# Transformer block chain with four attentions, two expert layers, one feed-forward

A Trainium2 kernel in raw Bass, and a series of changes to it. Each change is traced through the code, then its result is given.

The phases in `order` run one after another, and within an attention every engine walks the same step list in the same order, with the middle batches in a `Fori` loop. In an attention, projections pass through the single PSUM tensor `misc`, whose uses are numbered and handed over by `misc_filled` and `misc_drained`. Queries and keys are split into three parts in `qp` and `kp`, stored by the sync queue to `q_scr` and `k_scr`, and loaded back rearranged into `Qst` and `Kst`, one half per batch parity. VectorE reduces the scores to negated maxima, which travel through `misc` and `mrow` into extra rows of `Qst`. The expert and feed-forward phases work in four blocks of 512 rows, with rings of eight hidden and gated tiles. Ordering across engines and DMAs is by semaphore counts, most of them computed from batch, group, slot, tile, block or `misc` use numbers.

## The inputs

The reference program's inputs, by name, type and shape:

~~~text
x: float32 [8, 256, 128]
ctx_1024: float32 [8, 512, 128]
g_xattn: float32 [2]
g_ffn: float32 [2]
L0_xattn_Wq: float32 [128, 128]
L0_xattn_bq: float32 [128]
L0_xattn_Wk: float32 [128, 128]
L0_xattn_bk: float32 [128]
L0_xattn_Wv: float32 [128, 128]
L0_xattn_bv: float32 [128]
L0_xattn_Wo: float32 [128, 128]
L0_xattn_bo: float32 [128]
L0_ffn_gate_w: float32 [8, 128]
L0_ffn_gate_b: float32 [8]
L0_ffn_w1: float32 [8, 512, 128]
L0_ffn_b1: float32 [8, 512]
L0_ffn_w2: float32 [8, 128, 512]
L0_ffn_b2: float32 [8, 128]
L1_xattn_sa_wq: float32 [128, 128]
L1_xattn_sa_bq: float32 [128]
L1_xattn_sa_wk: float32 [128, 128]
L1_xattn_sa_bk: float32 [128]
L1_xattn_sa_wv: float32 [128, 128]
L1_xattn_sa_bv: float32 [128]
L1_xattn_ln1_g: float32 [128]
L1_xattn_ln1_b: float32 [128]
L1_xattn_ca_wq: float32 [128, 128]
L1_xattn_ca_bq: float32 [128]
L1_xattn_ca_wk: float32 [128, 128]
L1_xattn_ca_bk: float32 [128]
L1_xattn_ca_wv: float32 [128, 128]
L1_xattn_ca_bv: float32 [128]
L1_xattn_ln2_g: float32 [128]
L1_xattn_ln2_b: float32 [128]
L1_xattn_fc1_w: float32 [128, 512]
L1_xattn_fc1_b: float32 [512]
L1_xattn_fc2_w: float32 [512, 128]
L1_xattn_fc2_b: float32 [128]
L1_xattn_ln3_g: float32 [128]
L1_xattn_ln3_b: float32 [128]
L1_ffn_g1: float32 [128]
L1_ffn_g2: float32 [128]
L1_ffn_wq: float32 [128, 128]
L1_ffn_wk: float32 [128, 32]
L1_ffn_wv: float32 [128, 32]
L1_ffn_wo: float32 [128, 128]
L1_ffn_gate: float32 [128, 4]
L1_ffn_w1: float32 [4, 128, 384]
L1_ffn_w2: float32 [4, 384, 128]
L1_ffn_w3: float32 [4, 128, 384]
~~~

## The kernel

This version passes the check below. Parts that the changes do not touch are left out, as marked.

~~~python
from contextlib import ExitStack
import numpy as np
import concourse.bass as bass
import concourse.mybir as mybir
from concourse.alu_op_type import AluOpType as ALU
F32 = mybir.dt.float32
BF16 = mybir.dt.bfloat16
ACT = mybir.ActivationFunctionType
AX = mybir.AxisListType
P = 128
D = 128
B = 8
SQ = 256
QT = SQ // P
SC = 512
HEADS = 16
HD = D // HEADS
PARTS = 3
ROWS = PARTS * PARTS * HD
MROW = 96
KROWS = MROW + PARTS
GH = 4
NG = HEADS // GH
VW = 32
SCALE = float(HD) ** -0.5
RING = 8
BIG = -1.0e30
E0, H0 = 8, 512
E1, H1 = 4, 384
HF = 512
BLK = 512
NBLK = B * SQ // BLK
BT = BLK // P
EPS = 1e-5
EPS_RMS = 1.1920928955078125e-07
class Lin:
    def __init__(self, k, m=0):
        self.k, self.m = k, m
    def __add__(self, o):
        return Lin(self.k + o.k, self.m + o.m) if isinstance(o, Lin) else Lin(self.k + o, self.m)
    def __sub__(self, o):
        return self + (-o)
    def __mul__(self, c):
        return Lin(self.k * c, self.m * c)
    def half(self):
        return Lin(self.k // 2, self.m // 2)
    def odd(self):
        return self.k % 2
    def on(self, j):
        return self.k if j is None or self.m == 0 else j * self.m + self.k
class Att:
    def __init__(self, n, name, keys, own_kv, rope, wo, tail):
        self.n, self.name, self.keys, self.own_kv, self.rope, self.wo, self.tail = n, name, keys, own_kv, rope, wo, tail
        self.kt = keys // P
        self.slots = HEADS * self.kt * SQ // 1024
        self.hps = HEADS // self.slots
        self.gs = self.slots // NG
ATTS = [
    Att(0, "att0", SC, False, False, True, "gate"),
    Att(1, "att1", SQ, True, False, False, "affine"),
    Att(2, "att2", SC, False, False, False, "affine"),
    Att(3, "att3", SQ, True, True, True, "rms"),
]
SLOT0 = [sum(a.slots for a in ATTS[:n]) * B for n in range(4)]
IN0 = [sum((1 if a.own_kv else 2) for a in ATTS[:n]) * 16 * B // 2 for n in range(4)]
def att_steps(a, misc0):
    gs, sl = a.gs, a.slots
    segs = []
    count = [misc0]
    def number(steps, iters):
        uses = sum(s[3] for s in steps)
        out = []
        for kind, b, arg, use in steps:
            out.append((kind, b, arg, Lin(count[0], uses if iters else 0) if use else None))
            count[0] += use
        if iters:
            count[0] += uses * (iters - 1)
        segs.append((iters, out))
    def s_units(b, s, out, u):
        out.append(("S", b, (s, u), 0))
        if u == 1 and s % gs == gs - 1:
            out.append(("maxsplit", b, s // gs, 0))
    def project(b):
        return [("q", b, None, 1), ("k", b, None, 1)]
    def output(b):
        it = {6: [("ctx", b, 0, 1)], 7: [("ctx", b, 1, 1)], 15: [("nT", b, None, 1)]}
        if a.wo:
            it[8] = [("aT", b, None, 1)]
            it[11] = [("proj", b, None, 1)]
            it[14] = [("apply", b, None, 0)]
        else:
            it[8] = [("resid", b, None, 0)]
            it[12] = [("apply", b, None, 0)]
        return it
    def body(b, first, left):
        items = {p: [] for p in range(16)}
        def put(p, *steps):
            items[p] += list(steps)
        put(1, ("maxT", b, 1, 1))
        if left >= 2:
            put(2, ("q", b + 2, None, 1), ("qsplit", b + 2, None, 0))
            put(4, ("k", b + 2, None, 1), ("ksplit", b + 2, 0, 0))
            if a.kt > 2:
                put(9, ("ksplit", b + 2, 1, 0))
        put(5, ("maxT", b, 2, 1))
        if not first:
            for p, st in output(b - 1).items():
                put(p, *st)
            put(15, ("store", b - 1, None, 0))
        put(9, ("maxT", b, 3, 1))
        if left >= 1:
            put(10, ("v", b + 1, None, 1))
            put(13, ("maxT", b + 1, 0, 1))
        out = []
        if left >= 1:
            out.append(("loadqk", b + 1, None, 0))
        if not first:
            out.append(("loadres", b - 1, None, 0))
        for s in range(sl):
            out.append(("E", b, s, 0))
            t = s + 2 * gs
            lead = (b, t) if t < sl else (b + 1, t - sl)
            has = t < sl or left >= 1
            if has:
                s_units(*lead, out, 0)
            per = 16 // sl
            out += items[per * s]
            if s >= gs or not first:
                out.append(("AV", b if s >= gs else b - 1, ((s // gs - 1) % NG, s % gs), 0))
            if has:
                s_units(*lead, out, 1)
            if per == 2:
                out += items[per * s + 1]
        if left >= 3:
            out.append(("loadin", b + 3, None, 0))
        return out
    pre = [("loadin", Lin(b), None, 0) for b in range(2)]
    for b in range(2):
        pre += project(Lin(b)) + [("qsplit", Lin(b), None, 0), ("ksplit", Lin(b), 0, 0)]
        if a.kt > 2:
            pre.append(("ksplit", Lin(b), 1, 0))
        if b == 0:
            pre += [("loadqk", Lin(0), None, 0), ("v", Lin(0), None, 1), ("loadin", Lin(2), None, 0)]
            for s in range(2 * gs):
                for u in range(2):
                    s_units(Lin(0), s, pre, u)
    pre.append(("maxT", Lin(0), 0, 1))
    number(pre, None)
    number(body(Lin(0), True, 7), None)
    iters = (B - 4) // 2
# ... lines 151 to 160 left out
def program(nc, dram, outs):
    es = ExitStack()
    with es:
        def sb(name, shape, dt=F32):
            return es.enter_context(nc.sbuf_tensor(name, shape, dt))
        def sem(name):
            return es.enter_context(nc.semaphore(name))
        def scratch(name, shape, dt=F32):
            return nc.dram_tensor(name, shape, dt, kind="Internal").ap()
        T = B * SQ
# ... lines 171 to 175 left out
        RES = {"att0": ("x", "x1"), "att1": ("z", "y1"), "att2": ("y1", "y2"), "att3": ("z4", "u")}
        NEXT = {"att0": "moe0", "att1": "att2", "att2": "ffn", "att3": "moe1"}
        e_ps = es.enter_context(nc.psum_tensor("e_ps", [P, 2, 1024], F32))
        s_ps = es.enter_context(nc.psum_tensor("s_ps", [P, 2, 512], F32))
        av_ps = es.enter_context(nc.psum_tensor("av_ps", [P, 512], F32))
        misc = es.enter_context(nc.psum_tensor("misc", [P, 512], F32))
# ... lines 182 to 185 left out
        WI = {n: i for i, n in enumerate(("att0_q", "att0_k", "att0_v", "att0_o", "att1_q", "att1_k", "att1_v",
# ... lines 187 to 189 left out
        VI = {n: i for i, n in enumerate(("att0_bo", "att0_bv", "att1_bv", "att2_bv", "att1_g", "att1_b",
                                          "att2_g", "att2_b", "ffn_g", "ffn_b", "g1", "att3_g"))}
        cols = sb("cols", [P, 8])
        CI = {n: i for i, n in enumerate(("att0_q", "att0_k", "att1_q", "att1_k", "att2_q", "att2_k", "fc2_b"))}
# ... lines 194 to 196 left out
        GI = {"att0": 0, "ffn": 1, "moe0": 2, "moe1": 3}
# ... lines 198 to 225 left out
        OT = sb("OT", [P, 2, NG, SQ])
# ... lines 227 to 306 left out
        y_filled = sem("y_filled")
        y_ready = sem("y_ready")
        plan = []
        misc_at = 0
        stored_at = 0
        fstat_at = fnorm_at = fload_at = 0
        hid_at = mask_at = ga_at = gate_at = yb_at = 0
        order = ["norm0", "att0", "moe0", "att1", "att2", "ffn", "att3", "moe1"]
        atts = {a.name: a for a in ATTS}
        for name in order:
            ph = {"name": name, "misc": misc_at, "stored": stored_at}
            if name in atts:
                ph["att"] = atts[name]
                ph["segs"], misc_at = att_steps(atts[name], misc_at)
                stored_at += 2 * 16 * B // 2
            else:
                ph.update(fstat=fstat_at, fnorm=fnorm_at, fload=fload_at, hid=hid_at, mask=mask_at,
                          ga=ga_at, gate=gate_at, y=yb_at)
                misc_at += NBLK * {"norm0": 1, "moe0": 4, "ffn": 2, "moe1": 3}[name]
                stored_at += 16 * NBLK // 2 * {"norm0": 1, "moe0": 3, "ffn": 3, "moe1": 1}[name]
                fload_at += 16 * NBLK // 2 * {"norm0": 1, "moe0": 2, "ffn": 3, "moe1": 3}[name]
                fstat_at += NBLK * {"norm0": 1, "moe0": 1, "ffn": 3, "moe1": 0}[name]
                fnorm_at += NBLK * {"norm0": 1, "moe0": 1, "ffn": 1, "moe1": 0}[name]
                hid_at += NBLK * {"norm0": 0, "moe0": E0 * 4, "ffn": 4, "moe1": E1 * 3}[name]
                ga_at += NBLK * {"norm0": 0, "moe0": E0 * 4, "ffn": 0, "moe1": E1 * 3}[name]
                mask_at += NBLK * {"norm0": 0, "moe0": E0, "ffn": 0, "moe1": E1}[name]
                gate_at += NBLK * {"norm0": 0, "moe0": 1, "ffn": 0, "moe1": 1}[name]
                yb_at += NBLK * (name != "norm0")
            plan.append(ph)
        FF = {
            "norm0": dict(misc=1, loads=1, stats=1, norm=1, stores=1),
# ... lines 338 to 343 left out
        CONSTS = 16 * 6
        WEIGHTS = 16 * (16 + 11)
        WEIGHTS2 = WEIGHTS + 16 * 5
        STORED0 = [next(p["stored"] for p in plan if p["name"] == a.name) for a in ATTS]
        V_USE = {}
        for ph in plan:
            if "att" in ph:
                for iters, steps in ph["segs"]:
                    for st in steps:
                        if st[0] == "v":
                            V_USE[(ph["name"], st[1].k, st[1].m)] = st[3]
        def v_made(a, b):
            if (a.name, b.k, b.m) in V_USE:
                return V_USE[(a.name, b.k, b.m)] + 1
            base = V_USE[(a.name, 2, 2)]
            return Lin(base.k + (b.k - 2) * (base.m // 2) + 1, base.m if b.m else 0)
        def tail_misc(ph, i):
            return FF_ORDER[ph["name"]].index(("nT", i))
        block = es.enter_context(nc.Block())
        def batch_no(a, b):
            return b + B * a.n
        def group_no(a, b, g):
            return (b + B * a.n) * NG + g
        def slot_no(a, b, s):
            return b * a.slots + (SLOT0[a.n] + s)
        def in_count(a, b):
            per = 16 if a.own_kv else 32
            return b.half() * per + (IN0[a.n] + per)
        def value(eng, c, j):
            return c.on(j) if j is None or c.m == 0 else eng.snap(c.on(j))
        def run_att(eng, ph, step_fn):
            for iters, steps in ph["segs"]:
                if iters:
                    with eng.Fori(0, iters) as j:
                        for st in steps:
                            step_fn(ph["att"], st[0], st[1], st[2], st[3], j)
                else:
                    for st in steps:
                        step_fn(ph["att"], st[0], st[1], st[2], st[3], None)
        @block.sync
        def _(sp):
            n_const = [0]
            def const(dst, src):
                sp.dma_start(dst, src).then_inc(const_loaded, 16)
                n_const[0] += 1
            def weight(dst, src):
                sp.dma_start(dst, src).then_inc(weights_loaded, 16)
            const(ident[:, :], dram["ident"])
            const(mask_f[:, :, :], dram["masks"])
            const(gates[:, 0:2], dram["g_xattn"].partition_broadcast(P))
            const(gates[:, 2:4], dram["g_ffn"].partition_broadcast(P))
            const(cols[:, :], dram["cols"])
            const(sel_f[:, :, :], dram["sel"])
            assert n_const[0] * 16 == CONSTS
            def load_block(ph, i):
                name, f = ph["name"], FF[ph["name"]]
                par = i % 2
                if i >= 2:
                    sp.wait_ge(out_stored[par], ph["stored"] + 16 * f["stores"] * (i // 2))
                if name != "norm0":
                    sp.dma_start(fin[:, par, :], feat[name][:, i * BLK:(i + 1) * BLK]).then_inc(f_loaded[par], 16)
                blk = slice(i * BLK, (i + 1) * BLK)
                for dst, src in {"norm0": [(fres, "x")], "moe0": [(fres, "x1")], "ffn": [(fres, "y2"), (fres2, "x2")],
                                 "moe1": [(fres, "u"), (fres2, "x3")]}[name]:
                    sp.dma_start(dst[:, par, :, :], rows[src][blk, :].rearrange("(t p) d -> p t d", p=P)) \
                        .then_inc(f_loaded[par], 16)
            def store_block(ph, i):
                name, f, par = ph["name"], FF[ph["name"]], i % 2
                blk = slice(i * BLK, (i + 1) * BLK)
                if f["norm"]:
                    sp.wait_ge(misc_drained, ph["misc"] + tail_misc(ph, i) + 1)
                    nxt = {"norm0": "att0", "moe0": "att1", "ffn": "att3"}[name]
                    sp.dma_start(feat[nxt][:, blk], fT[:, :]).then_inc(out_stored[par], 16)
                else:
                    sp.wait_ge(y_ready, ph["y"] + i + 1)
                    sp.wait_ge(f_norm, 3 * NBLK + i + 1)
                for src, dst in {"norm0": [], "moe0": [(ft1, "x2"), (ft2, "z")], "ffn": [(ft2, "x3"), (ft3, "z4")],
                                 "moe1": [(ft1, "out")]}[name]:
                    sp.dma_start(rows[dst][blk, :].rearrange("(t p) d -> p t d", p=P), src[:, :, :]) \
                        .then_inc(out_stored[par], 16)
            def att_step(a, kind, b, arg, m, j):
                n = batch_no(a, b)
                par = b.odd()
                if kind == "loadin":
                    at = value(sp, b, j)
                    if b.m or b.k >= 2:
                        sp.wait_ge(misc_filled, v_made(a, b - 2).on(j))
                    src = feat[a.name].rearrange("p (b c) -> b p c", c=SQ)
                    sp.dma_start(inT[:, par, :], src[at]).then_inc(in_loaded[par], 16)
                    if not a.own_kv:
                        sp.dma_start(ctxT[:, par, :], dram["ctxT"][at]).then_inc(in_loaded[par], 16)
                elif kind == "qsplit":
                    before = value(sp, n.half() * 96, j)
                    sp.wait_ge(q_split, (n + 1).on(j))
                    if n.m or n.k >= 2:
                        sp.wait_ge(qk_loaded[par], before)
                    sp.dma_start(q_scr[par].rearrange("t p c -> p t c"), qp[:, :, :]).then_inc(q_stored[par], 16)
                elif kind == "ksplit" and arg == a.kt // 2 - 1:
                    sp.wait_ge(k_split, (n + 1).on(j))
                    dst = k_scr[par].rearrange("t p c -> p t c")[:, :, 0:a.keys]
                    sp.dma_start(dst[:, 0:3, :], kp[:, :, 0:a.keys]).then_inc(k_stored[par], 16)
                    sp.dma_start(dst[:, 3:5, :], kp[:, 0:2, 0:a.keys]).then_inc(k_stored[par], 16)
                elif kind == "loadqk":
                    stored_q = value(sp, (n.half() + 1) * 16, j)
                    stored_k = value(sp, (n.half() + 1) * 32, j)
                    if b.m or b.k >= 2:
                        used = value(sp, slot_no(a, b - 1, 0), j)
                        sp.wait_ge(e_filled, used)
                    sp.wait_ge(q_stored[par], stored_q)
                    q_src = q_scr[par].rearrange("t (d h) c -> (t d) h c", h=HEADS)
                    k_src = k_scr[par].rearrange("t (d h) c -> (t d) h c", h=HEADS)
                    w = PARTS * HD
                    for r in range(PARTS):
                        sp.dma_start(Qst[w * r:w * r + w, par, :, :], q_src).then_inc(qk_loaded[par], 16)
                    sp.wait_ge(k_stored[par], stored_k)
                    for r in range(PARTS):
                        sp.dma_start(Kst[w * r:w * r + w, par, :, 0:a.keys],
                                     k_src[HD * r:HD * r + w, :, 0:a.keys]).then_inc(qk_loaded[par], 16)
                elif kind == "maxT":
                    sp.wait_ge(misc_drained, (m + 1).on(j))
                    sp.dma_start(Qst[MROW:MROW + PARTS, par, GH * arg:GH * arg + GH, :], mrow[:, arg % 2, :]) \
                        .then_inc(rows_landed[arg % 2], 16)
                elif kind == "loadres":
                    src = rows[RES[a.name][0]].rearrange("(b t p) d -> b p t d", p=P, t=QT)
                    sp.dma_start(res[:, par, :, :], src[b.on(j)]).then_inc(res_loaded[par], 16)
                elif kind == "nT":
                    at = value(sp, b, j)
                    sp.wait_ge(misc_drained, (m + 1).on(j))
                    dst = rows[RES[a.name][1]].rearrange("(b t p) d -> b p t d", p=P, t=QT)
                    own = newres if a.tail != "affine" else normed
                    sp.dma_start(dst[at], own[:, par, :, :]).then_inc(out_stored[par], 16)
                    dst = feat[NEXT[a.name]].rearrange("p (b c) -> b p c", c=SQ)
                    sp.dma_start(dst[at], nT[:, :]).then_inc(out_stored[par], 16)
            for ph in plan:
                if ph["stored"]:
                    sp.wait_ge(out_stored[0], ph["stored"])
                    sp.wait_ge(out_stored[1], ph["stored"])
                if ph["name"] == "norm0":
                    load_block(ph, 0)
# ... lines 483 to 509 left out
                else:
                    load_block(ph, 0)
                    load_block(ph, 1)
                    for i in range(NBLK):
                        store_block(ph, i)
                        if i + 2 < NBLK:
                            load_block(ph, i + 2)
            sp.wait_ge(out_stored[0], plan[-1]["stored"] + 16 * NBLK // 2)
            sp.wait_ge(out_stored[1], plan[-1]["stored"] + 16 * NBLK // 2)
        @block.gpsimd
        def _(po):
# ... lines 521 to 527 left out
            def split(src, parts, r, c0, c1, sem_in, count, j):
                po.drain()
                po.wait_ge(sem_in, count)
                po.tensor_tensor(r[:, c0:c1], src[:, c0:c1], parts[:, 0, c0:c1], ALU.subtract)
                po.drain()
                po.tensor_copy(parts[:, 1, c0:c1], r[:, c0:c1])
                po.drain()
                return po.tensor_tensor(parts[:, 2, c0:c1], r[:, c0:c1], parts[:, 1, c0:c1], ALU.subtract)
# ... lines 536 to 564 left out
            def rsqrt(t, how):
                if how == 2:
                    po.tensor_tensor(rin[:, 0:t], mv[:, 0:t, 0], mv[:, 0:t, 0], ALU.mult)
                    po.drain()
                    po.tensor_tensor(rin[:, 0:t], rin[:, 0:t], mv[:, 0:t, 1], ALU.add)
                    po.drain()
                    po.tensor_tensor(rin[:, 0:t], rin[:, 0:t], epss[:, 1, 0:t], ALU.add)
                else:
                    po.tensor_tensor(rin[:, 0:t], mv[:, 0:t, 1], epss[:, 0, 0:t], ALU.add)
                po.drain()
                return po.tensor_tensor(rstd[:, 0:t], rin[:, 0:t], nhalf[:, 0:t], ALU.pow)
# ... lines 576 to 587 left out
        def _(act):
# ... lines 589 to 592 left out
            act.activation(identb[:, :], ident[:, :], ACT.Copy)
            act.activation(qbias[:, :], cols[:, :], ACT.Copy, scale=SCALE).then_inc(consts_made, 1)
            act.wait_ge(consts_made, 1)
            act.wait_ge(weights_loaded, WEIGHTS)
            def att_step(a, kind, b, arg, m, j):
# ... lines 598 to 607 left out
                elif kind == "AV" and arg[1] == a.gs - 1:
                    act.wait_ge(av_filled, (group_no(a, b, arg[0]) + 1).on(j))
                    act.activation(OT[:, par, arg[0], :], av_ps[:, 0:SQ], ACT.Copy).then_inc(av_drained, 1)
                elif kind == "q" and not a.rope:
                    act.wait_ge(misc_filled, (m + 1).on(j))
                    if n.m or n.k >= 1:
                        act.wait_ge(q_stored[1 - par], ((n + 1).half() * 16).on(j))
                    c = CI[a.name + "_q"]
                    act.activation(qf[:, :], misc[:, 0:SQ], ACT.Identity, bias=qbias[:, c:c + 1], scale=SCALE)
# ... lines 617 to 620 left out
                elif kind == "k" and not a.rope:
                    act.wait_ge(misc_filled, (m + 1).on(j))
                    if n.m or n.k >= 1:
                        act.wait_ge(k_stored[1 - par], ((n + 1).half() * 32).on(j))
                    c = CI[a.name + "_k"]
                    act.activation(kf[:, 0:a.keys], misc[:, 0:a.keys], ACT.Identity, bias=cols[:, c:c + 1])
                    act.activation(kp[:, 0, 0:a.keys], misc[:, 0:a.keys], ACT.Identity, bias=cols[:, c:c + 1]) \
                        .then_inc(k_ready, 1)
                    act.wait_ge(k_ready, (n + 1).on(j))
                    act.sem_inc(misc_drained, 1)
                elif kind == "aT":
                    act.wait_ge(misc_filled, (m + 1).on(j))
                    act.activation(aT[:, :], misc[:, 0:SQ], ACT.Copy).then_inc(misc_drained, 1)
                elif kind == "nT":
                    act.wait_ge(misc_filled, (m + 1).on(j))
                    act.wait_ge(out_stored[1 - par], ((b + 1).half() * 32 + STORED0[a.n]).on(j))
                    act.activation(nT[:, :], misc[:, 0:SQ], ACT.Copy).then_inc(misc_drained, 1)
            def ff_block(ph):
                name, f = ph["name"], FF[ph["name"]]
                for kind, i in FF_STEPS[name]:
                    if kind == "nT":
                        act.wait_ge(misc_filled, ph["misc"] + FF_ORDER[name].index((kind, i)) + 1)
                        act.wait_ge(out_stored[1 - i % 2], ph["stored"] + 16 * f["stores"] * ((i + 1) // 2))
                        act.activation(fT[:, :], misc[:, :], ACT.Copy).then_inc(misc_drained, 1)
                    elif kind == "choose" and name == "moe1":
                        act.wait_ge(exp_in, i + 1)
                        act.activation(lg3[:, :, 0:E1], lg2[:, :, 0:E1], ACT.Exp).then_inc(exp_out, 1)
                    elif kind == "y":
                        act.wait_ge(y_filled, ph["y"] + i + 1)
                        if i:
                            act.wait_ge(misc_filled, ph["misc"] + FF_ORDER[name].index(("back", i - 1)) + 1)
                        bias = cols[:, CI["fc2_b"]:CI["fc2_b"] + 1] if name == "ffn" else 0.0
                        act.activation(ysb[:, :], av_ps[:, :], ACT.Identity, bias=bias).then_inc(y_ready, 1)
                    elif isinstance(kind, tuple) and kind[0] == "h":
                        e, t = kind[1:]
                        c = i * f["hid"] + e * f["tiles"] + t
                        act.wait_ge(hid_filled, ph["hid"] + c + 1)
                        if name == "ffn":
                            if c >= 8:
                                act.wait_ge(gated_used, ph["hid"] + c - 7)
                            act.activation(hid[:, c % 8, :], hid_ps[:, c % 4, :], ACT.Relu,
                                           bias=fc1b[:, t:t + 1]).then_inc(hid_ready, 1)
# ... lines 663 to 667 left out
                        else:
                            if c >= 8:
                                act.wait_ge(gated_ready, NBLK * E0 * 4 + c - 7)
                            act.activation(hid[:, c % 8, :], hid_ps[:, 2 * (c % 2), :], ACT.Silu) \
                                .then_inc(hid_ready, 1)
# ... lines 673 to 678 left out
        def _(ve):
            ve.wait_ge(zeroed, 1)
            ve.wait_ge(consts_made, 1)
            def stats_of(src, t):
                ve.drain()
                for i in range(t):
                    ve.bn_stats(stats[:, i, :], src[:, i, :])
                ve.drain()
                for i in range(t):
                    last = ve.bn_aggr(mv[:, i, :], stats[:, i, :])
                return last
            def apply_norm(dst, src, t, rms=False):
                for i in range(t):
                    if rms:
                        last = ve.tensor_scalar(dst[:, i, :], src[:, i, :], rstd[:, i:i + 1], None, ALU.mult)
                    else:
                        last = ve.tensor_scalar(dst[:, i, :], src[:, i, :], mv[:, i, 0:1], rstd[:, i:i + 1],
                                                ALU.subtract, ALU.mult)
                return last
            def over(v, t):
                return vecs[:, VI[v], :].unsqueeze(1).to_broadcast([P, t, D])
            def att_step(a, kind, b, arg, m, j):
                n = batch_no(a, b)
                par = b.odd()
                if kind == "S":
# ... lines 704 to 708 left out
                    if s % a.gs == 0 and u == 0 and (gn.m or gn.k >= 4):
                        ve.wait_ge(max_split, (gn - 3).on(j))
                    if a.kt == 4:
                        h = s
                        ve.tensor_reduce(nmax[:, g, u, h % GH:h % GH + 1], s_ps[:, u, :], AX.X, ALU.max,
                                         negate=True).then_inc(s_drained, 1)
                    else:
                        h = 2 * s + u
                        ve.tensor_reduce(nmax[:, g, :, h % GH:h % GH + 1],
                                         s_ps[:, u, :].rearrange("p (t k) -> p t k", t=QT), AX.X, ALU.max,
                                         negate=True).then_inc(s_drained, 1)
                elif kind == "maxT":
                    gn = group_no(a, b, arg)
                    ve.wait_ge(misc_filled, (m + 1).on(j))
                    if gn.m or gn.k >= 2:
                        ve.wait_ge(rows_landed[arg % 2], (gn.half() * 16).on(j))
                    ve.tensor_copy(mrow[:, arg % 2, :], misc[0:PARTS * GH, :].bitcast(BF16)[:, 0:SQ]) \
                        .then_inc(misc_drained, 1)
                elif kind in ("q", "k") and a.rope:
                    first = 0 if kind == "q" else 2
                    dst, parts, ready = (qf, qp, q_ready) if kind == "q" else (kf, kp, k_ready)
                    ve.drain()
                    ve.wait_ge(misc_filled, (m + 1).on(j))
                    stored, per = (q_stored, 16) if kind == "q" else (k_stored, 32)
                    ve.wait_ge(stored[1 - par], ((n + 1).half() * per).on(j))
                    ve.tensor_tensor(rt[:, 0, :], misc[:, 0:SQ], ropes[:, first, :], ALU.mult)
                    ve.tensor_tensor(rt[:, 1, :], misc[:, SQ:2 * SQ], ropes[:, first + 1, :], ALU.mult) \
                        .then_inc(misc_drained, 1)
                    ve.drain()
                    ve.tensor_tensor(dst[:, 0:SQ], rt[:, 0, :], rt[:, 1, :], ALU.add)
                    ve.drain()
                    ve.tensor_copy(parts[:, 0, 0:SQ], dst[:, 0:SQ]).then_inc(ready, 1)
                elif kind == "v":
                    ve.wait_ge(misc_filled, (m + 1).on(j))
                    if n.m or n.k >= 2:
                        ve.wait_ge(av_filled, group_no(a, b - 1, 0).on(j))
                    dst = Vx[:, par, 0:a.kt, :, 0:HD]
                    src = misc[:, 0:a.kt * D].rearrange("p (t h d) -> p t h d", t=a.kt, h=HEADS)
                    for t in range(a.kt):
                        if a.rope:
                            last = ve.tensor_copy(dst[:, t], src[:, t])
                        else:
                            bv = vecs[:, VI[a.name + "_bv"], :].rearrange("p (h d) -> p h d", h=HEADS)
                            last = ve.tensor_tensor(dst[:, t], src[:, t], bv, ALU.add)
                    last.then_inc(misc_drained, 1)
                elif kind == "ctx":
                    ve.drain()
                    ve.wait_ge(misc_filled, (m + 1).on(j))
                    src = misc[:, :].rearrange("p (h c) -> p h c", c=VW)
                    ve.reciprocal(rden[:, :].unsqueeze(2), src[:, :, HD:HD + 1])
                    ve.drain()
                    ve.tensor_tensor(att[:, arg, :].rearrange("p (h d) -> p h d", h=HEADS), src[:, :, 0:HD],
                                     rden[:, :].unsqueeze(2).to_broadcast([P, HEADS, HD]), ALU.mult) \
                        .then_inc(misc_drained, 1)
                elif kind in ("resid", "proj"):
                    ve.drain()
                    ve.wait_ge(res_loaded[par], ((n.half() + 1) * 16).on(j))
                    ve.wait_ge(out_stored[par], (b.half() * 32 + STORED0[a.n]).on(j))
                    new, old = newres[:, par, :, :], res[:, par, :, :]
                    if kind == "resid":
                        ve.tensor_tensor(new, old, att[:, :, :], ALU.add)
                    else:
                        ve.wait_ge(misc_filled, (m + 1).on(j))
                        src = misc[:, 0:SQ].rearrange("p (t d) -> p t d", t=QT)
                        if a.tail == "gate":
# ... lines 774 to 811 left out
            def ff_block(ph):
                name, f = ph["name"], FF[ph["name"]]
                for kind, i in FF_STEPS[name]:
# ... lines 815 to 825 left out
                    elif kind == "gate":
                        ve.wait_ge(misc_filled, idx + 1)
                        e = f["experts"]
                        src = misc[:, 0:BT * e].rearrange("p (t e) -> p t e", e=e)
                        ve.drain()
                        if name == "moe0":
                            ve.tensor_tensor(lg[:, :, :], src, gb0[:, :].unsqueeze(1).to_broadcast([P, BT, E0]),
                                             ALU.add).then_inc(misc_drained, 1)
                        else:
                            ve.tensor_copy(lg[:, :, 0:E1], src).then_inc(misc_drained, 1)
                    elif kind == "choose":
                        e = f["experts"]
# ... lines 838 to 841 left out
                        else:
# ... lines 843 to 866 left out
                            ve.reciprocal(mn[:, :], mx[:, :])
                            ve.drain()
                            ve.tensor_tensor(oh1[:, :, 0:E1], l3, wide(mn), ALU.mult).then_inc(gate_ready, 1)
                    elif kind == "spread":
                        ve.wait_ge(misc_filled, idx + 1)
                        if i:
                            ve.wait_ge(mask_filled, ph["mask"] + i * f["experts"])
                        if name == "moe0":
                            src = misc[0:E0, :].bitcast(BF16)[:, 0:BLK]
                            ve.tensor_copy(ohT[:, :], src)
                            ve.tensor_copy(ohTf[:, :], src).then_inc(misc_drained, 1)
                        else:
                            ve.tensor_copy(ohTf[0:E1, :], misc[0:E1, :]).then_inc(misc_drained, 1)
                    elif isinstance(kind, tuple) and kind[0] == "h" and name != "ffn":
                        e, t = kind[1:]
                        c = i * f["hid"] + e * f["tiles"] + t
                        ve.wait_ge(hid_ready, ph["hid"] + c + 1)
                        if c >= 8:
                            ve.wait_ge(gated_used, ph["hid"] + c - 7)
                        mk = i * f["experts"] + e
                        ve.wait_ge(mask_filled, ph["mask"] + mk + 1)
                        if name == "moe0":
                            ve.tensor_tensor(gated[:, c % 8, :], hid[:, c % 8, :], s_ps[:, mk % 2, :], ALU.mult) \
                                .then_inc(gated_ready, 1)
                        else:
                            ve.wait_ge(hid_filled, ph["hid"] + c + 1)
                            ve.drain()
                            ve.tensor_tensor(tmp[:, :], hid[:, c % 8, :], hid_ps[:, 2 * (c % 2) + 1, :], ALU.mult)
# ... lines 895 to 897 left out
                    elif kind == "back":
                        ve.wait_ge(misc_filled, idx + 1)
                        ve.wait_ge(f_loaded[par], loaded)
                        ve.wait_ge(out_stored[1 - par], stored)
                        src = misc[:, :].rearrange("p (t d) -> p t d", t=BT)
                        g = tg[:, GI[name]:GI[name] + 1]
                        ve.drain()
                        if name == "moe0":
                            ve.scalar_tensor_tensor(out=ft1[:, :, :], in0=src, scalar=g, in1=fres[:, par, :, :],
                                                    op0=ALU.mult, op1=ALU.add).then_inc(misc_drained, 1)
                            stats_of(ft1, BT).then_inc(f_stats, 1)
                        elif name == "ffn":
                            ve.tensor_tensor(ft1[:, :, :], src, fres[:, par, :, :], ALU.add).then_inc(misc_drained, 1)
                            stats_of(ft1, BT).then_inc(f_stats, 1)
                        else:
                            ve.tensor_tensor(ft2[:, :, :], src, fres[:, par, :, :], ALU.add).then_inc(misc_drained, 1)
                            ve.drain()
                            ve.scalar_tensor_tensor(out=ft1[:, :, :], in0=ft2[:, :, :], scalar=g,
                                                    in1=fres2[:, par, :, :], op0=ALU.mult, op1=ALU.add) \
                                .then_inc(f_norm, 1)
                    elif kind == "tail2":
                        ve.wait_ge(f_rstd, ph["fstat"] + i * f["stats"] + 1)
                        if name == "moe0":
                            if i:
# ... lines 922 to 950 left out
        def _(pe):
            pe.wait_ge(consts_made, 1)
            pe.wait_ge(zeroed, 1)
            def take_misc(m, j):
                if m.m or m.k > 0:
                    pe.wait_ge(misc_drained, m.on(j))
# ... lines 957 to 1065 left out
            def ff_block(ph):
                name, f = ph["name"], FF[ph["name"]]
                ybase = {"moe0": 0, "ffn": 1, "moe1": 2}.get(name, 0)
                for kind, i in FF_STEPS[name]:
# ... lines 1070 to 1131 left out
                    elif isinstance(kind, tuple) and kind[0] == "down":
# ... lines 1133 to 1145 left out
                        if end:
                            pe.wait_ge(gated_used, ph["hid"] + c + 1)
                            pe.sem_inc(y_filled, 1)
                    elif kind == "back":
                        pe.wait_ge(y_ready, ph["y"] + i + 1)
                        for t in range(BT):
                            last = pe.transpose(misc[:, t * P:t * P + P], ysb[:, t * P:t * P + P], ident[:, :])
                        last.then_inc(misc_filled, 1)
            for n, ph in enumerate(plan):
                if n == 1:
# ... lines 1156 to 1162 left out
def ff_steps(name, experts, tiles, lag):
# ... lines 1164 to 1168 left out
    def tail(i):
        if name == "moe1":
            return [("back", i)]
        if name == "moe0":
            return [("back", i), ("tail2", i), ("nT", i)]
        return [("back", i), ("tail2", i), ("tail3", i), ("tail4", i), ("nT", i)]
    def gate(i):
        return [("gate", i), ("choose", i), ("spread", i)] if name != "ffn" else []
    out += gate(0)
    for i in range(NBLK):
# ... lines 1179 to 1182 left out
        if i:
            t0 = tail(i - 1)
            pos = {"moe0": [3, 12, 16], "moe1": [3], "ffn": [1, 2, 3, 4, 5]}[name]
            for p, s in zip(pos, t0):
                extra.setdefault(p, []).append(s)
        if i + 1 < NBLK and name != "ffn":
            pos = {"moe0": [19, 20, 30], "moe1": [5, 6, 10]}[name]
            for p, s in zip(pos, gate(i + 1)):
                extra.setdefault(p, []).append(s)
        for n in range(len(work) + lag):
            if n < len(work):
                e, t = work[n]
                if t == 0 and name != "ffn":
# ... lines 1196 to 1203 left out
FF_STEPS = {"norm0": ff_steps("norm0", 0, 0, 0), "moe0": ff_steps("moe0", E0, 4, 4), "ffn": ff_steps("ffn", 1, 4, 4),
            "moe1": ff_steps("moe1", E1, 3, 2)}
FF_ORDER = {n: [s for s in st if s[0] in ("nT", "gate", "spread", "back")] for n, st in FF_STEPS.items()}
def kernel(**inputs):
# ... lines 1208 to 1260 left out
    dram = {n: nc.dram_tensor(f"in_{n}", v.shape, mybir.dt.from_np(v.dtype), kind="ExternalInput").ap()
            for n, v in host.items()}
    out = nc.dram_tensor("out", (B * SQ, D), F32, kind="ExternalOutput").ap()
# ... lines 1264 to 1267 left out
~~~

## The check

Each version is built for the chip and then run in the instruction-level simulator with its race detector on. The run must end, and the outputs must be finite and agree with the reference within bounds. A version can fail by a data race (a PSUM bank conflict among them), a semaphore race, a deadlock, NaN or inf, wrong values, a read of memory that it has not written, or a refusal by the build. The simulator fills memory that was never written with NaN and refuses most reads of bytes that still belong to an earlier tile.

## Change 1, to the kernel above

~~~diff
--- before.py
+++ after.py
@@ -395,6 +395,12 @@
             const(cols[:, :], dram["cols"])
             const(sel_f[:, :, :], dram["sel"])
             assert n_const[0] * 16 == CONSTS
+            count_regs = [sp.alloc_register(f"count{i}") for i in range(2)]
+            def early(c, j, i):
+                if j is None or c.m == 0:
+                    return c.k
+                sp.reg_mov(count_regs[i], c.on(j))
+                return count_regs[i]
             def load_block(ph, i):
                 name, f = ph["name"], FF[ph["name"]]
                 par = i % 2
@@ -433,7 +439,7 @@
                     if not a.own_kv:
                         sp.dma_start(ctxT[:, par, :], dram["ctxT"][at]).then_inc(in_loaded[par], 16)
                 elif kind == "qsplit":
-                    before = value(sp, n.half() * 96, j)
+                    before = early(n.half() * 96, j, 0)
                     sp.wait_ge(q_split, (n + 1).on(j))
                     if n.m or n.k >= 2:
                         sp.wait_ge(qk_loaded[par], before)
@@ -471,9 +477,9 @@
                     sp.wait_ge(misc_drained, (m + 1).on(j))
                     dst = rows[RES[a.name][1]].rearrange("(b t p) d -> b p t d", p=P, t=QT)
                     own = newres if a.tail != "affine" else normed
-                    sp.dma_start(dst[at], own[:, par, :, :]).then_inc(out_stored[par], 16)
+                    sp.dma_start(dst[b.on(j)], own[:, par, :, :]).then_inc(out_stored[par], 16)
                     dst = feat[NEXT[a.name]].rearrange("p (b c) -> b p c", c=SQ)
-                    sp.dma_start(dst[at], nT[:, :]).then_inc(out_stored[par], 16)
+                    sp.dma_start(dst[b.on(j)], nT[:, :]).then_inc(out_stored[par], 16)
             for ph in plan:
                 if ph["stored"]:
                     sp.wait_ge(out_stored[0], ph["stored"])
~~~

The change gives the sync queue two count registers, takes the `qsplit` count `before` through them, and indexes the two `nT` stores by `b.on(j)` instead of the snapped `at`. Two things are to be checked: whether the wait on `qk_loaded[par]` sees the current iteration's count in `count_regs[0]`, and whether `dst[b.on(j)]` names the same batch as `at` in every iteration.

`early` returns `c.k` when `j is None or c.m == 0`, which is what `value` gave there. Inside a loop it emits `sp.reg_mov(count_regs[i], c.on(j))` on the sync queue, so the move executes again on every trip. `qsplit` is the only caller and uses index 0. Behind the move come the `q_split` wait and the `qk_loaded[par]` wait, and no line between them writes the register. The wait is handed the register itself, not a value derived from it earlier. Its content is `n.half() * 96`: three Q loads and three K loads of 16 each for every earlier batch of that parity. The wait therefore sees the current trip's count.

In `nT`, `at` is `value(sp, b, j)`, which is either `b.on(j)` or `eng.snap(b.on(j))`. `Lin.on` gives `j * self.m + self.k`, and `j` does not change within a trip, so `dst[b.on(j)]` selects the same batch for both stores. `loadres` already indexes `src[b.on(j)]` this way. The `misc_drained` wait ahead of the stores and their two increments of 16 are unchanged.

Verdict: it passes the check.

Result: the version passed the check.

## Change 2, on top of change 1

~~~diff
--- before.py
+++ after.py
@@ -450,12 +450,13 @@
                     sp.dma_start(dst[:, 0:3, :], kp[:, :, 0:a.keys]).then_inc(k_stored[par], 16)
                     sp.dma_start(dst[:, 3:5, :], kp[:, 0:2, 0:a.keys]).then_inc(k_stored[par], 16)
                 elif kind == "loadqk":
-                    stored_q = value(sp, (n.half() + 1) * 16, j)
-                    stored_k = value(sp, (n.half() + 1) * 32, j)
+                    stored_q = early((n.half() + 1) * 16, j, 0)
+                    stored_k = early((n.half() + 1) * 32, j, 1)
                     if b.m or b.k >= 2:
                         used = value(sp, slot_no(a, b - 1, 0), j)
                         sp.wait_ge(e_filled, used)
                     sp.wait_ge(q_stored[par], stored_q)
+                    sp.wait_ge(k_stored[par], stored_k)
                     q_src = q_scr[par].rearrange("t (d h) c -> (t d) h c", h=HEADS)
                     k_src = k_scr[par].rearrange("t (d h) c -> (t d) h c", h=HEADS)
                     w = PARTS * HD
@@ -477,9 +478,9 @@
                     sp.wait_ge(misc_drained, (m + 1).on(j))
                     dst = rows[RES[a.name][1]].rearrange("(b t p) d -> b p t d", p=P, t=QT)
                     own = newres if a.tail != "affine" else normed
-                    sp.dma_start(dst[b.on(j)], own[:, par, :, :]).then_inc(out_stored[par], 16)
+                    sp.dma_start(dst[at], own[:, par, :, :]).then_inc(out_stored[par], 16)
                     dst = feat[NEXT[a.name]].rearrange("p (b c) -> b p c", c=SQ)
-                    sp.dma_start(dst[b.on(j)], nT[:, :]).then_inc(out_stored[par], 16)
+                    sp.dma_start(dst[at], nT[:, :]).then_inc(out_stored[par], 16)
             for ph in plan:
                 if ph["stored"]:
                     sp.wait_ge(out_stored[0], ph["stored"])
~~~

The change takes both `loadqk` store counts through `early`, adds a `k_stored[par]` wait ahead of the Q loads, and indexes the `nT` stores by `at` again. Two things are to be checked: whether `count_regs[0]` and `count_regs[1]` keep their counts until the last wait that uses them, and whether the store behind `k_stored[par]` is always issued before the added wait.

`loadqk` puts `(n.half() + 1) * 16` into `count_regs[0]` and `(n.half() + 1) * 32` into `count_regs[1]`. The other caller of `early` is `qsplit`, which writes index 0 and waits on it within its own step. From the two moves to the last `k_stored[par]` wait, behind the Q loads, the sync queue issues only semaphore waits, three DMA starts and, in a loop, the `eng.snap` that makes `used`. Neither register is rewritten, so both counts survive.

A K store step adds 2 × 16 = 32 to `k_stored[par]`, so batch `n` and its `n.half()` predecessors of that parity give exactly the awaited total. That step is `ksplit` with `arg == a.kt // 2 - 1`. `pre` holds it for batch 0 ahead of `loadqk` for batch 0, and for batch 1 ahead of every body. `body(b)` holds it for `b + 2`, and `loadqk` for `b + 2` opens the next body. The queue reaches the added wait only after passing the `k_split` wait and issuing both stores, so it awaits nothing but their completion. `at` is the snapped `b.on(j)`, the same batch index.

Verdict: it passes the check.

Result: the version passed the check.

## Change 3, on top of change 1

~~~diff
--- before.py
+++ after.py
@@ -352,11 +352,16 @@
                     for st in steps:
                         if st[0] == "v":
                             V_USE[(ph["name"], st[1].k, st[1].m)] = st[3]
-        def v_made(a, b):
+        def av_misc(a, b):
             if (a.name, b.k, b.m) in V_USE:
-                return V_USE[(a.name, b.k, b.m)] + 1
+                return misc_filled, V_USE[(a.name, b.k, b.m)] + 1
+            iters = (B - 4) // 2
+            if b.m == 2:
+                base = V_USE[(a.name, 2, 2)] if (a.name, 2, 2) in V_USE else None
+                per = base.m
+                return misc_filled, Lin(base.k + (b.k - 2) * (per // 2) + 1, per)
             base = V_USE[(a.name, 2, 2)]
-            return Lin(base.k + (b.k - 2) * (base.m // 2) + 1, base.m if b.m else 0)
+            return misc_filled, Lin(base.k + (b.k - 2) * (base.m // 2) + 1)
         def tail_misc(ph, i):
             return FF_ORDER[ph["name"]].index(("nT", i))
         block = es.enter_context(nc.Block())
@@ -431,18 +436,16 @@
                 n = batch_no(a, b)
                 par = b.odd()
                 if kind == "loadin":
-                    at = value(sp, b, j)
                     if b.m or b.k >= 2:
-                        sp.wait_ge(misc_filled, v_made(a, b - 2).on(j))
+                        sp.wait_ge(av_misc(a, b - 2)[0], av_misc(a, b - 2)[1].on(j))
                     src = feat[a.name].rearrange("p (b c) -> b p c", c=SQ)
-                    sp.dma_start(inT[:, par, :], src[at]).then_inc(in_loaded[par], 16)
+                    sp.dma_start(inT[:, par, :], src[b.on(j)]).then_inc(in_loaded[par], 16)
                     if not a.own_kv:
-                        sp.dma_start(ctxT[:, par, :], dram["ctxT"][at]).then_inc(in_loaded[par], 16)
+                        sp.dma_start(ctxT[:, par, :], dram["ctxT"][b.on(j)]).then_inc(in_loaded[par], 16)
                 elif kind == "qsplit":
-                    before = early(n.half() * 96, j, 0)
                     sp.wait_ge(q_split, (n + 1).on(j))
                     if n.m or n.k >= 2:
-                        sp.wait_ge(qk_loaded[par], before)
+                        sp.wait_ge(qk_loaded[par], (n.half() * 96).on(j))
                     sp.dma_start(q_scr[par].rearrange("t p c -> p t c"), qp[:, :, :]).then_inc(q_stored[par], 16)
                 elif kind == "ksplit" and arg == a.kt // 2 - 1:
                     sp.wait_ge(k_split, (n + 1).on(j))
@@ -456,13 +459,12 @@
                         used = value(sp, slot_no(a, b - 1, 0), j)
                         sp.wait_ge(e_filled, used)
                     sp.wait_ge(q_stored[par], stored_q)
+                    sp.wait_ge(k_stored[par], stored_k)
                     q_src = q_scr[par].rearrange("t (d h) c -> (t d) h c", h=HEADS)
                     k_src = k_scr[par].rearrange("t (d h) c -> (t d) h c", h=HEADS)
                     w = PARTS * HD
                     for r in range(PARTS):
                         sp.dma_start(Qst[w * r:w * r + w, par, :, :], q_src).then_inc(qk_loaded[par], 16)
-                    sp.wait_ge(k_stored[par], stored_k)
-                    for r in range(PARTS):
                         sp.dma_start(Kst[w * r:w * r + w, par, :, 0:a.keys],
                                      k_src[HD * r:HD * r + w, :, 0:a.keys]).then_inc(qk_loaded[par], 16)
                 elif kind == "maxT":
@@ -473,7 +475,6 @@
                     src = rows[RES[a.name][0]].rearrange("(b t p) d -> b p t d", p=P, t=QT)
                     sp.dma_start(res[:, par, :, :], src[b.on(j)]).then_inc(res_loaded[par], 16)
                 elif kind == "nT":
-                    at = value(sp, b, j)
                     sp.wait_ge(misc_drained, (m + 1).on(j))
                     dst = rows[RES[a.name][1]].rearrange("(b t p) d -> b p t d", p=P, t=QT)
                     own = newres if a.tail != "affine" else normed
~~~

The change replaces `v_made` by `av_misc`, uses direct expressions for several indices and the `qsplit` count, and pairs Q and K loads in one loop after both store waits. Two things are to be checked: whether `av_misc` yields the count at which `inT[:, par, :]` and `ctxT[:, par, :]` are free, and whether every waiter on `qk_loaded[par]` still covers the loads it needs under the new order.

`body(b, ...)` puts `("v", b + 1, None, 1)` and `("loadin", b + 3, None, 0)` in the same list, and `pre` pairs `("v", Lin(0), None, 1)` with `("loadin", Lin(2), None, 0)`. The lookup for a `loadin` subtracts 2 and keeps `m`, so its key is that of the paired `v` step and stands in `V_USE`. `av_misc` thus takes its first return: `misc_filled` and the use of `v` plus one. `v` is the last projection of its batch, after `q` and `k`, and `misc` uses are numbered in list order, so the input halves are free. `b.on(j)` is the expression that `value` snapped.

The new loop issues three Q and three K loads, still 6 × 16 = 96 per batch on `qk_loaded[par]`. `qsplit` waits for `n.half() * 96`, whole batches, which names the same transfers in either order. The Trainium skill's page "DMA: Bandwidth & Descriptors" states that an intermediate value does not tell which bytes landed, so no waiter can rest safely on part of the 96, and the version before passed the race detector. Both store counts are awaited ahead of the loop, and both stores stand earlier in the queue.

Verdict: it passes the check.

Result: the version passed the check.

## Change 4, on top of change 3

~~~diff
--- before.py
+++ after.py
@@ -310,7 +310,7 @@
         misc_at = 0
         stored_at = 0
         fstat_at = fnorm_at = fload_at = 0
-        hid_at = mask_at = ga_at = gate_at = yb_at = 0
+        hid_at = mask_at = gu_at = ga_at = gate_at = yb_at = 0
         order = ["norm0", "att0", "moe0", "att1", "att2", "ffn", "att3", "moe1"]
         atts = {a.name: a for a in ATTS}
         for name in order:
@@ -320,7 +320,7 @@
                 ph["segs"], misc_at = att_steps(atts[name], misc_at)
                 stored_at += 2 * 16 * B // 2
             else:
-                ph.update(fstat=fstat_at, fnorm=fnorm_at, fload=fload_at, hid=hid_at, mask=mask_at,
+                ph.update(fstat=fstat_at, fnorm=fnorm_at, fload=fload_at, hid=hid_at, mask=mask_at, gu=gu_at,
                           ga=ga_at, gate=gate_at, y=yb_at)
                 misc_at += NBLK * {"norm0": 1, "moe0": 4, "ffn": 2, "moe1": 3}[name]
                 stored_at += 16 * NBLK // 2 * {"norm0": 1, "moe0": 3, "ffn": 3, "moe1": 1}[name]
@@ -328,7 +328,6 @@
                 fstat_at += NBLK * {"norm0": 1, "moe0": 1, "ffn": 3, "moe1": 0}[name]
                 fnorm_at += NBLK * {"norm0": 1, "moe0": 1, "ffn": 1, "moe1": 0}[name]
                 hid_at += NBLK * {"norm0": 0, "moe0": E0 * 4, "ffn": 4, "moe1": E1 * 3}[name]
-                ga_at += NBLK * {"norm0": 0, "moe0": E0 * 4, "ffn": 0, "moe1": E1 * 3}[name]
                 mask_at += NBLK * {"norm0": 0, "moe0": E0, "ffn": 0, "moe1": E1}[name]
                 gate_at += NBLK * {"norm0": 0, "moe0": 1, "ffn": 0, "moe1": 1}[name]
                 yb_at += NBLK * (name != "norm0")
@@ -400,12 +399,6 @@
             const(cols[:, :], dram["cols"])
             const(sel_f[:, :, :], dram["sel"])
             assert n_const[0] * 16 == CONSTS
-            count_regs = [sp.alloc_register(f"count{i}") for i in range(2)]
-            def early(c, j, i):
-                if j is None or c.m == 0:
-                    return c.k
-                sp.reg_mov(count_regs[i], c.on(j))
-                return count_regs[i]
             def load_block(ph, i):
                 name, f = ph["name"], FF[ph["name"]]
                 par = i % 2
@@ -877,7 +870,7 @@
                     elif kind == "spread":
                         ve.wait_ge(misc_filled, idx + 1)
                         if i:
-                            ve.wait_ge(mask_filled, ph["mask"] + i * f["experts"])
+                            ve.wait_ge(y_filled, ph["y"] + i)
                         if name == "moe0":
                             src = misc[0:E0, :].bitcast(BF16)[:, 0:BLK]
                             ve.tensor_copy(ohT[:, :], src)
@@ -1193,7 +1186,7 @@
             for p, s in zip(pos, t0):
                 extra.setdefault(p, []).append(s)
         if i + 1 < NBLK and name != "ffn":
-            pos = {"moe0": [19, 20, 30], "moe1": [5, 6, 10]}[name]
+            pos = {"moe0": [19, 20, 25], "moe1": [5, 6, 10]}[name]
             for p, s in zip(pos, gate(i + 1)):
                 extra.setdefault(p, []).append(s)
         for n in range(len(work) + lag):
~~~

The change adds a `gu` base, drops the `ga_at` increment and `early`, makes `spread` wait on `y_filled` and moves it from 30 to 25 in `moe0`. Two things are to be checked: whether `y_filled` can reach `ph["y"] + i` without work that `ve` issues after that `spread`, and whether every count based on `ph["ga"]` matches the increments earlier phases made.

In `moe0`, 8 experts times 4 tiles give 32 `h` pairs per block, numbered 0 to 31. The `spread` for block `i + 1` is placed inside block `i`, now at position 25. `norm0` adds nothing to `yb_at`, so `ph["y"]` is 0 and the `spread` for block 1 waits for `y_filled` to reach 1. TensorE raises `y_filled` once per block, under `if end:`, after `pe.wait_ge(gated_used, ph["hid"] + c + 1)`; for block 0 that means all 32 gated tiles consumed.

VectorE writes those tiles itself, in `ve.tensor_tensor(gated[:, c % 8, :], ...)`. Its stream is in order, and at least pairs 26 to 31 stand behind the `spread`. VectorE waits for `y_filled`, TensorE waits for gated tiles not yet written, `gated_used` stays below 32, and `y_filled` stays 0. The circle closes.

For `moe0`, `ph["ga"]` is 0 either way. For `moe1` it is now 0, while `moe0` would have added 4 × 32 = 128, the `NBLK * E0 * 4` that ScalarE uses; any count built on it there is 128 short. Such a second fault lies in a later phase, which is never reached because block 0 of `moe0` never ends.

Verdict: it deadlocks.

Result: the version deadlocked.

~~~text
DeadlockException: Deadlock detected!
simulate(): machine quiescent with 36 timeline(s) still parked — deadlock:
  core 0 I-12245: parked on DeviceAcquire { device: Engine { engine: PE, component: WAIT_STAGE }, role: OTHER, parts: DeviceParts { mask: 65535, mode: 0 } }
  core 0 I-12245: parked on SemWait { wait: SyncWait { sync_type: semaphore, id: 145, ant_name: Some("gated_ready"), wait_mode: sem_ge_imm, wait_value: Some(27), wait_reg: None }, receive_overhead_ns: 29 }
  core 0 I-12247: parked on DeviceAcquire { device: Engine { engine: PE, component: WAIT_STAGE }, role: OTHER, parts: DeviceParts { mask: 65535, mode: 0 } }
  core 0 I-12249: parked on DeviceAcquire { device: Engine { engine: PE, component: WAIT_STAGE }, role: OTHER, parts: DeviceParts { mask: 65535, mode: 0 } }
[cut]
~~~

## Change 5, on top of change 3

~~~diff
--- before.py
+++ after.py
@@ -453,13 +453,12 @@
                     sp.dma_start(dst[:, 0:3, :], kp[:, :, 0:a.keys]).then_inc(k_stored[par], 16)
                     sp.dma_start(dst[:, 3:5, :], kp[:, 0:2, 0:a.keys]).then_inc(k_stored[par], 16)
                 elif kind == "loadqk":
-                    stored_q = value(sp, (n.half() + 1) * 16, j)
-                    stored_k = value(sp, (n.half() + 1) * 32, j)
+                    stored_q = early((n.half() + 1) * 16, j, 0)
+                    stored_k = early((n.half() + 1) * 32, j, 1)
                     if b.m or b.k >= 2:
                         used = value(sp, slot_no(a, b - 1, 0), j)
                         sp.wait_ge(e_filled, used)
                     sp.wait_ge(q_stored[par], stored_q)
-                    sp.wait_ge(k_stored[par], stored_k)
                     q_src = q_scr[par].rearrange("t (d h) c -> (t d) h c", h=HEADS)
                     k_src = k_scr[par].rearrange("t (d h) c -> (t d) h c", h=HEADS)
                     w = PARTS * HD
~~~

The change computes both `loadqk` store counts through `early` and removes the `k_stored[par]` wait ahead of the loop that issues the Q and K loads. Two things are to be checked: whether the stores into `k_scr[par]` are ordered before the `Kst` loads that read them, and whether `count_regs[0]` holds the `stored_q` count when `q_stored[par]` is awaited.

In `pre`, the sync queue handles batch 0 as `qsplit`, `ksplit`, `loadqk`. The K step issues `sp.dma_start(dst[:, 0:3, :], kp[:, :, 0:a.keys])` into `k_scr[0]` and adds 16 to `k_stored[0]`. `loadqk` then waits for `q_stored[0]` to reach 16 and starts the loop; at `r = 0` the `Kst` load reads `k_src[0:24]`, which is parts 0 to 2, the bytes of that store. `stored_k` is computed, yet no wait on this queue takes it any more. For batch 0 there is no `e_filled` wait either.

Both transfers stand on one queue, which is no order. The Trainium skill's page "DMA: Bandwidth & Descriptors" states that a DMA reading what an earlier one wrote needs a wait on the earlier one's semaphore. The 128-partition store spreads over 16 engines and the 24-partition load over 12. The Q store was issued before the K stores, so its count says nothing about them.

`count_regs[0]` is written in this step and read by the `q_stored[par]` wait with no write between; in `pre` the count is the constant 16. That place holds, but the `Kst` load can read `k_scr[0]` before the store lands, on a chip too.

Verdict: it fails with a data race.

Result: the version failed with a data race.

~~~text
RaceCondition: Single-core race (core 0)
READ(k_parts) without proper synchronization with prior op WRITE(k_parts) that updates k_stored0 to 16, but this READ only waited on k_stored0 >= 0. Both are SDMA packets (numbered per (queue, engine) ring, over the whole run, in the order their producers registered them): prior is packets on HWDGE queue of SP (qSPDynamicHW) engines 0,1,2,3,4,5,6,7,8,9,10,11,12,13,14,15 (#46 on engine 0); current is packets on HWDGE queue of SP (qSPDynamicHW) engines 0,1,2,3,4,5,6,7,8,9,10,11 (#49 on engine 0): the two DMAs spray these bytes over their engines differently (or the simulator does not know which  [cut]
[cut]
~~~

## Change 6, on top of change 2

~~~diff
--- before.py
+++ after.py
@@ -24,6 +24,8 @@
 VW = 32
 SCALE = float(HD) ** -0.5
 RING = 8
+M0 = 1
+LQ, LR, LI = 1, 4, 12
 BIG = -1.0e30
 E0, H0 = 8, 512
 E1, H1 = 4, 384
@@ -55,6 +57,7 @@
         self.slots = HEADS * self.kt * SQ // 1024
         self.hps = HEADS // self.slots
         self.gs = self.slots // NG
+        self.lead = 2 * self.gs + self.gs // 2
 ATTS = [
     Att(0, "att0", SC, False, False, True, "gate"),
     Att(1, "att1", SQ, True, False, False, "affine"),
@@ -96,29 +99,34 @@
         items = {p: [] for p in range(16)}
         def put(p, *steps):
             items[p] += list(steps)
-        put(1, ("maxT", b, 1, 1))
+        put(M0, ("maxT", b, 1, 1))
+        if left >= 1:
+            put(LQ, ("loadqk", b + 1, None, 0))
+        if not first:
+            put(LR, ("loadres", b - 1, None, 0))
+        put(M0 + 4, ("maxT", b, 2, 1))
+        put(M0 + 8, ("maxT", b, 3, 1))
+        if left >= 1:
+            put(M0 + 12, ("maxT", b + 1, 0, 1))
         if left >= 2:
             put(2, ("q", b + 2, None, 1), ("qsplit", b + 2, None, 0))
             put(4, ("k", b + 2, None, 1), ("ksplit", b + 2, 0, 0))
+            put(5, ("qstore", b + 2, None, 0))
             if a.kt > 2:
                 put(9, ("ksplit", b + 2, 1, 0))
-        put(5, ("maxT", b, 2, 1))
+            put(10 if a.kt == 2 else 14, ("kstore", b + 2, None, 0))
         if not first:
             for p, st in output(b - 1).items():
                 put(p, *st)
             put(15, ("store", b - 1, None, 0))
-        put(9, ("maxT", b, 3, 1))
         if left >= 1:
             put(10, ("v", b + 1, None, 1))
-            put(13, ("maxT", b + 1, 0, 1))
+        if left >= 3:
+            put(LI, ("loadin", b + 3, None, 0))
         out = []
-        if left >= 1:
-            out.append(("loadqk", b + 1, None, 0))
-        if not first:
-            out.append(("loadres", b - 1, None, 0))
         for s in range(sl):
             out.append(("E", b, s, 0))
-            t = s + 2 * gs
+            t = s + a.lead
             lead = (b, t) if t < sl else (b + 1, t - sl)
             has = t < sl or left >= 1
             if has:
@@ -131,17 +139,16 @@
                 s_units(*lead, out, 1)
             if per == 2:
                 out += items[per * s + 1]
-        if left >= 3:
-            out.append(("loadin", b + 3, None, 0))
         return out
     pre = [("loadin", Lin(b), None, 0) for b in range(2)]
     for b in range(2):
         pre += project(Lin(b)) + [("qsplit", Lin(b), None, 0), ("ksplit", Lin(b), 0, 0)]
         if a.kt > 2:
             pre.append(("ksplit", Lin(b), 1, 0))
+        pre += [("qstore", Lin(b), None, 0), ("kstore", Lin(b), None, 0)]
         if b == 0:
             pre += [("loadqk", Lin(0), None, 0), ("v", Lin(0), None, 1), ("loadin", Lin(2), None, 0)]
-            for s in range(2 * gs):
+            for s in range(a.lead):
                 for u in range(2):
                     s_units(Lin(0), s, pre, u)
     pre.append(("maxT", Lin(0), 0, 1))
@@ -438,7 +445,7 @@
                     sp.dma_start(inT[:, par, :], src[at]).then_inc(in_loaded[par], 16)
                     if not a.own_kv:
                         sp.dma_start(ctxT[:, par, :], dram["ctxT"][at]).then_inc(in_loaded[par], 16)
-                elif kind == "qsplit":
+                elif kind == "qstore":
                     before = early(n.half() * 96, j, 0)
                     sp.wait_ge(q_split, (n + 1).on(j))
                     if n.m or n.k >= 2:
@@ -456,7 +463,6 @@
                         used = value(sp, slot_no(a, b - 1, 0), j)
                         sp.wait_ge(e_filled, used)
                     sp.wait_ge(q_stored[par], stored_q)
-                    sp.wait_ge(k_stored[par], stored_k)
                     q_src = q_scr[par].rearrange("t (d h) c -> (t d) h c", h=HEADS)
                     k_src = k_scr[par].rearrange("t (d h) c -> (t d) h c", h=HEADS)
                     w = PARTS * HD
@@ -635,6 +641,13 @@
                         .then_inc(k_ready, 1)
                     act.wait_ge(k_ready, (n + 1).on(j))
                     act.sem_inc(misc_drained, 1)
+                elif kind == "maxT":
+                    gn = group_no(a, b, arg)
+                    act.wait_ge(misc_filled, (m + 1).on(j))
+                    if gn.m or gn.k >= 2:
+                        act.wait_ge(rows_landed[arg % 2], (gn.half() * 16).on(j))
+                    act.activation(mrow[:, arg % 2, :], misc[0:PARTS * GH, :].bitcast(BF16)[:, 0:SQ], ACT.Copy) \
+                        .then_inc(misc_drained, 1)
                 elif kind == "aT":
                     act.wait_ge(misc_filled, (m + 1).on(j))
                     act.activation(aT[:, :], misc[:, 0:SQ], ACT.Copy).then_inc(misc_drained, 1)
@@ -724,13 +737,6 @@
                         ve.tensor_reduce(nmax[:, g, :, h % GH:h % GH + 1],
                                          s_ps[:, u, :].rearrange("p (t k) -> p t k", t=QT), AX.X, ALU.max,
                                          negate=True).then_inc(s_drained, 1)
-                elif kind == "maxT":
-                    gn = group_no(a, b, arg)
-                    ve.wait_ge(misc_filled, (m + 1).on(j))
-                    if gn.m or gn.k >= 2:
-                        ve.wait_ge(rows_landed[arg % 2], (gn.half() * 16).on(j))
-                    ve.tensor_copy(mrow[:, arg % 2, :], misc[0:PARTS * GH, :].bitcast(BF16)[:, 0:SQ]) \
-                        .then_inc(misc_drained, 1)
                 elif kind in ("q", "k") and a.rope:
                     first = 0 if kind == "q" else 2
                     dst, parts, ready = (qf, qp, q_ready) if kind == "q" else (kf, kp, k_ready)
~~~

The change deepens the score lead, reschedules loads, adds `qstore` and `kstore` steps with the Q store under `qstore`, drops the earlier `k_stored` wait and moves `maxT` to ScalarE. Two things are to be checked: whether each batch's `kp` is stored exactly once, and whether earlier loads from `k_scr[par]` have finished before that store, given where `qstore` now waits on `qk_loaded[par]`.

The K store stays under `kind == "ksplit" and arg == a.kt // 2 - 1`: `arg` 1 when `a.kt` is 4, `arg` 0 when it is 2. `pre` lists one such step for each of batches 0 and 1, and `body(b)` one for `b + 2`. `kstore` matches no branch on the sync queue, so each `kp` is stored once. `qstore` is also listed once per batch, ahead of that batch's `loadqk`.

With `a.kt` 4, a body has `qstore` at position 5 and the K store at 9, so the wait for `n.half() * 96` precedes it. With `a.kt` 2 the store is at 4, ahead of `qstore`. There its own `k_split` wait orders it: the GPSIMD split follows `k_ready`, raised after `misc_filled` shows the `k` projection of batch `n`. On TensorE that projection stands behind scores of batch `n - 2`, which read the `Kst` half those loads fill. The Trainium skill's page "TensorE: Matmul & The Clock Gate" states that matmuls start and complete in program order, so the loads have landed. In `pre`, the phase's opening `out_stored` waits cover the loads of the attentions before.

Verdict: it passes the check.

Result: the version passed the check.
